# A change to a kernel

A Trainium2 kernel in Tile for eight cores. Each change is traced through the code before it is run; then its result is given, and at the end why.

## The reference

~~~python
import numpy as np
import jax
import jax.numpy as jnp
def _softmax(x, axis=-1):
    return jax.nn.softmax(x, axis=axis)
def _gelu(x):
    return jax.nn.gelu(x, approximate=True)
def _silu(x):
    return jax.nn.silu(x)
def _sigmoid(x):
    return jax.nn.sigmoid(x)
def _layernorm(x, axis=-1, eps=1e-05):
    m = jnp.mean(x, axis=axis, keepdims=True)
    v = jnp.var(x, axis=axis, keepdims=True)
    return (x - m) / jnp.sqrt(v + eps)
def _scatter_add(tgt, idx, src, axis=0):
    return tgt.at[idx].add(src)
def _segment_sum(src, seg, n):
    return jax.ops.segment_sum(src, seg, n)
kernel_name = 'mk_flamingo_gated_d1_seqx_r4_825e32'
def setup_float32(seed: int=0):
    np.random.seed(seed)
    _w = jnp.asarray
    def _rec_inputs():
        import jax
        import jax.numpy as jnp
        _rk = jax.random.key(0)
        x = 7.22e-05 + 1 * jax.random.normal(jax.random.fold_in(_rk, 1), (4, 512, 512), jnp.float32)
        _lenS = 512 - jax.random.randint(jax.random.fold_in(_rk, 7), (4,), 0, max(1, 512 // 4) + 1, jnp.int32)
        _lenS2 = 512 - jax.random.randint(jax.random.fold_in(_rk, 8), (4,), 0, max(1, 512 // 4) + 1, jnp.int32)
        _ctx_1024P = jax.random.normal(jax.random.fold_in(_rk, 11), (4, 16, 256), jnp.float32)
        _ctx_1024c = jax.random.dirichlet(jax.random.fold_in(_rk, 511), 0.3 * jnp.ones((16,), jnp.float32), (4, 512))
        _ctx_1024t = jnp.einsum('bsk,bkd->bsd', _ctx_1024c, _ctx_1024P)
        _ctx_1024t = _ctx_1024t * jax.lax.rsqrt(jnp.mean(jnp.square(_ctx_1024t)) + 1e-12) * 0.953939
        ctx_1024 = 2.81802e-05 + 1.00001 * (_ctx_1024t + 0.3 * jax.random.normal(jax.random.fold_in(_rk, 611), (4, 512, 256), jnp.float32))
        _g = jax.random.normal(jax.random.fold_in(_rk, 9001), (2, 1), jnp.float32)
        _g = jnp.sign(_g) * jnp.maximum(jnp.abs(_g), 1.0) + (_g == 0) * 1.0
        g_xattn = _g[0]
        g_ffn = _g[1]
        return (x, ctx_1024, g_xattn, g_ffn)
    x, ctx_1024, g_xattn, g_ffn = _rec_inputs()
    def _L0_xattn_setup():
        import jax, jax.numpy as jnp
        import numpy as np
        key = jax.random.key(0)
        ks = jax.random.split(key, 6)
        B, L, N, C, D = (8, 128, 512, 256, 128)
        return {'teacher_logits': jax.random.normal(ks[0], (B, L, N), dtype=jnp.float32), 'teacher_features': jax.random.normal(ks[1], (B, N, C), dtype=jnp.float32), 'Wq': jax.random.normal(ks[2], (D, C), dtype=jnp.float32) * (1.0 / np.sqrt(C)), 'bq': jnp.zeros((D,), dtype=jnp.float32), 'Wk': jax.random.normal(ks[3], (D, C), dtype=jnp.float32) * (1.0 / np.sqrt(C)), 'bk': jnp.zeros((D,), dtype=jnp.float32)}
    _L0_xattn_all = _L0_xattn_setup()
    _L0_xattn_in = {k: v for k, v in _L0_xattn_all.items() if k in ('Wq', 'bq', 'Wk', 'bk')}
    del _L0_xattn_all
    def _L0_ffn_setup():
        import jax, jax.numpy as jnp
        import numpy as np
        D_MODEL = 512
        D_EXPERT = 2048
        EPS = 1e-08
        def ternary_quant(w):
            scale = jnp.mean(jnp.abs(w)) + EPS
            q = jnp.clip(jnp.round(w / scale), -1.0, 1.0) * scale
            return w + jax.lax.stop_gradient(q - w)
        key = jax.random.key(0)
        k_x, k_up, k_gate, k_down = jax.random.split(key, 4)
        std_in = 1.0 / np.sqrt(D_MODEL)
        std_exp = 1.0 / np.sqrt(D_EXPERT)
        return {'x': jax.random.normal(k_x, (4, 512, D_MODEL), dtype=jnp.float32), 'W_up': jax.random.normal(k_up, (D_EXPERT, D_MODEL), dtype=jnp.float32) * std_in, 'W_gate': jax.random.normal(k_gate, (D_EXPERT, D_MODEL), dtype=jnp.float32) * std_in, 'W_down': jax.random.normal(k_down, (D_MODEL, D_EXPERT), dtype=jnp.float32) * std_exp}
    _L0_ffn_all = _L0_ffn_setup()
    _L0_ffn_in = {k: v for k, v in _L0_ffn_all.items() if k in ('W_up', 'W_gate', 'W_down')}
    del _L0_ffn_all
    return {'x': x, 'ctx_1024': ctx_1024, 'g_xattn': g_xattn, 'g_ffn': g_ffn, 'L0_xattn_Wq': _L0_xattn_in['Wq'], 'L0_xattn_bq': _L0_xattn_in['bq'], 'L0_xattn_Wk': _L0_xattn_in['Wk'], 'L0_xattn_bk': _L0_xattn_in['bk'], 'L0_ffn_W_up': _L0_ffn_in['W_up'], 'L0_ffn_W_gate': _L0_ffn_in['W_gate'], 'L0_ffn_W_down': _L0_ffn_in['W_down']}
def reference_float32(x, ctx_1024, g_xattn, g_ffn, L0_xattn_Wq, L0_xattn_bq, L0_xattn_Wk, L0_xattn_bk, L0_ffn_W_up, L0_ffn_W_gate, L0_ffn_W_down):
    import jax
    import jax.numpy as jnp
    def _L0_xattn_ref(teacher_logits, teacher_features, Wq, bq, Wk, bk):
        import jax, jax.numpy as jnp
        import numpy as np
        query = jnp.einsum('bnc,dc->bnd', teacher_features, Wq) + bq
        key = jnp.einsum('bnc,dc->bnd', teacher_features, Wk) + bk
        energy = jnp.einsum('bnd,bmd->bnm', query, key)
        attention = jax.nn.softmax(energy, axis=-1)
        x_m = jnp.einsum('bln,bmn->blm', teacher_logits, attention)
        return x_m
    def _L0_ffn_ref(x, W_up, W_gate, W_down):
        import jax, jax.numpy as jnp
        import numpy as np
        D_MODEL = 512
        D_EXPERT = 2048
        EPS = 1e-08
        def ternary_quant(w):
            scale = jnp.mean(jnp.abs(w)) + EPS
            q = jnp.clip(jnp.round(w / scale), -1.0, 1.0) * scale
            return w + jax.lax.stop_gradient(q - w)
        wu = ternary_quant(W_up)
        wg = ternary_quant(W_gate)
        wd = ternary_quant(W_down)
        up = jnp.einsum('bsd,ed->bse', x, wu)
        gate = jnp.einsum('bsd,ed->bse', x, wg)
        hidden = jax.nn.silu(up) * gate
        return jnp.einsum('bse,de->bsd', hidden, wd)
    x = x + jnp.tanh(g_xattn[0]) * _L0_xattn_ref(_layernorm(x, axis=-1), ctx_1024, L0_xattn_Wq, L0_xattn_bq, L0_xattn_Wk, L0_xattn_bk)
    x = x + jnp.tanh(g_ffn[0]) * _L0_ffn_ref(_layernorm(x, axis=-1), L0_ffn_W_up, L0_ffn_W_gate, L0_ffn_W_down)
    return x
_drawn_inputs = setup_float32
def setup_float32(seed=0):
    import zlib
    import numpy as np
    out = dict(_drawn_inputs(seed))
    spreads = {'L0_xattn_bq': (0.0, 0.1), 'L0_xattn_bk': (0.0, 0.1)}
    factors = {}
    for name, (base, spread) in spreads.items():
        noise = np.random.default_rng([zlib.crc32(name.encode()), seed]).standard_normal(out[name].shape)
        drawn = base * np.exp(spread * noise) if base else spread * noise
        out[name] = jnp.asarray(drawn.astype(out[name].dtype))
    for name, factor in factors.items():
        out[name] = (out[name] * factor).astype(out[name].dtype)
    return out
def setup_inputs():
    return {k: jnp.asarray(v).astype(jnp.bfloat16) for k, v in setup_float32(0).items()}
def reference(**inputs):
    out = reference_float32(**{k: v.astype(jnp.float32) for k, v in inputs.items()})
    return jax.tree.map(lambda v: v.astype(jnp.bfloat16), out)
~~~

## The kernel

This version passes the check below.

~~~python
import concourse.bass as bass
import concourse.tile as tile
from concourse import mybir
from concourse.libnrt import PhysicalAddress, get_dma_mask_from_physical, logical_to_physical_core_id
F32 = mybir.dt.float32
BF16 = mybir.dt.bfloat16
U16 = mybir.dt.uint16
ALU = mybir.AluOpType
ACT = mybir.ActivationFunctionType
AX = mybir.AxisListType
ET = mybir.EngineType
G8 = [list(range(8))]
NW = 2048 * 512
def input_shard_spec():
    b = ("core_a", "core_b")
    e = ("core_a", "core_b", "hbm")
    return {
        "x": (b, "hbm", None),
        "ctx_1024": (b, None, None),
        "L0_ffn_W_up": (e, None),
        "L0_ffn_W_gate": (e, None),
        "L0_ffn_W_down": (None, e),
    }
def kernel(tc, ins, outs):
    with (
        tc.sbuf_pool(name="sb", bufs=1) as sb,
        tc.psum_pool(name="ps", bufs=1) as pp,
        tc.manual_schedule(engines={ET.PE, ET.Activation, ET.DVE, ET.Pool, ET.SP}),
    ):
        _body(tc, ins, outs, sb, pp)
def _body(tc, ins, outs, sb, pp):
    nc = tc.nc
    V, S, PE = nc.vector, nc.scalar, nc.tensor
    out = outs[0][:, :, :].flatten_outer_dims()
    x_in = ins["x"][:, :, :].flatten_outer_dims()
    ctx_in = ins["ctx_1024"][:, :, :].flatten_outer_dims()
    def T(shape, dt, name):
        return sb.tile(shape, dt, name=name)
    def PB(k, shape, dt=F32):
        return pp.tile(shape, dt, name=f"bank{k}", tag=f"bank{k}")
    wraw = T([128, 3, 1024], BF16, "wraw")
    xs = T([128, 2, 512], BF16, "xs")
    cs = T([128, 4, 256], BF16, "cs")
    wqk = T([128, 2, 256], BF16, "wqk")
    bqk = T([128, 2], BF16, "bqk")
    gg = T([128, 2], BF16, "gg")
    nc.sync.dma_start(out=cs[:], in_=ctx_in.rearrange("(t p) c -> p t c", p=128))
    nc.sync.dma_start(out=wqk[:, 1], in_=ins["L0_xattn_Wk"][:, :])
    nc.sync.dma_start(out=wqk[:, 0], in_=ins["L0_xattn_Wq"][:, :])
    nc.sync.dma_start(out=wraw[:, 0].rearrange("p (j d) -> p j d", j=2), in_=ins["L0_ffn_W_up"][:, :].rearrange("(j p) d -> p j d", p=128))
    nc.sync.dma_start(out=bqk[:, 0:1], in_=ins["L0_xattn_bq"][:].unsqueeze(1))
    nc.sync.dma_start(out=bqk[:, 1:2], in_=ins["L0_xattn_bk"][:].unsqueeze(1))
    nc.sync.dma_start(out=xs[:], in_=x_in.rearrange("(t p) d -> p t d", p=128))
    nc.sync.dma_start(out=wraw[:, 1].rearrange("p (j d) -> p j d", j=2), in_=ins["L0_ffn_W_gate"][:, :].rearrange("(j p) d -> p j d", p=128))
    nc.sync.dma_start(out=gg[:, 0:1], in_=ins["g_xattn"][:].unsqueeze(0).to_broadcast([128, 1]))
    nc.sync.dma_start(out=gg[:, 1:2], in_=ins["g_ffn"][:].unsqueeze(0).to_broadcast([128, 1]))
    nc.sync.dma_start(out=wraw[:, 2].rearrange("p (t e) -> p t e", t=4), in_=ins["L0_ffn_W_down"][:, :].rearrange("(t p) e -> p t e", p=128))
    S.preload_act_table_set("natural_log_exp_and_others")
    stat_all = T([128, 8, 2], F32, "stat_all")
    stat_d = T([128, 8, 2], F32, "stat_d")
    w_all = [[T([128, 8, 4, 128], BF16, f"w_all{m}{j}") for j in range(2)] for m in range(2)]
    wd_all = [T([128, 8, 512], BF16, f"wd_all{j}") for j in range(2)]
    o_all = [T([128, 8, 256], BF16, f"o_all{k}") for k in range(4)]
    zw = T([128, 128], BF16, "zw")
    nc.vector.memset(zw[:], 0.0)
    with tc.collective(
        replica_groups=G8,
        shared_outs=[stat_all[:], stat_d[:]] + [w_all[m][j][:] for m in range(2) for j in range(2)] + [t[:] for t in wd_all] + [t[:] for t in o_all],
        sems=12,
    ) as cc:
        def bcast(k, dst, src, pat="R p f -> S p R f"):
            n = cc.remote_dma_broadcast_einops(dst, src, remote_sem=cc.sems[k], repeat=pat)
            cc.wait_inc(cc.sems[k], n, acquire=[dst])
        ident = T([128, 128], BF16, "ident")
        V.memset(ident[:], 1.0)
        nc.gpsimd.affine_select(out=ident[:], in_=ident[:], compare_op=ALU.is_equal, fill=0.0, base=0, pattern=[[-1, 128]], channel_multiplier=1)
        onesb = T([128, 128], BF16, "onesb")
        V.memset(onesb[:], 1.0)
        invd = T([128, 128], BF16, "invd")
        V.memset(invd[:], 1.0 / 512)
        ones = T([128, 128], F32, "ones")
        V.memset(ones[:], 1.0)
        pst = T([128, 4], F32, "pst")
        V.memset(pst[:], 0.0)
        c192 = T([128, 1], F32, "c192")
        V.memset(c192[:], 192.0)
        eps = T([128, 1], F32, "eps")
        V.memset(eps[:], 1e-5)
        wmp = PB(1, [128, 128])
        def warm(n, o=wmp[:]):
            for _ in range(n):
                PE.matmul(o, zw[:], zw[:], start=True, stop=True)
        warm(23)
        cT = T([128, 2, 512], BF16, "cT")
        pc = [PB(3, [128, 512], BF16), PB(4, [128, 512], BF16)]
        for c in range(2):
            for t in range(4):
                PE.transpose(pc[c][:, t * 128:(t + 1) * 128], cs[:, t, c * 128:(c + 1) * 128], ident[:])
        wqkT = T([128, 2, 2, 128], BF16, "wqkT")
        pw = [PB(2, [128, 2, 128], BF16), PB(7, [128, 2, 128], BF16)]
        for m in (1, 0):
            for c in range(2):
                PE.transpose(pw[m][:, c], wqk[:, m, c * 128:(c + 1) * 128], ident[:])
        S.copy(cT[:, 0], pc[0][:])
        V.tensor_copy(cT[:, 1], pc[1][:])
        S.copy(wqkT[:, 1], pw[1][:])
        V.tensor_copy(wqkT[:, 0], pw[0][:])
        bqf = T([128, 2], F32, "bqf")
        V.tensor_copy(bqf[:], bqk[:])
        tg = T([128, 2], F32, "tg")
        warm(6)
        B = [5, 6, 3, 4]
        qkT = T([128, 2, 512], BF16, "qkT")
        pq = [[PB(B[2 - 2 * m + n], [128, 256]) for n in range(2)] for m in range(2)]
        for m in (1, 0):
            for n in range(2):
                for c in range(2):
                    PE.matmul(pq[m][n][:], wqkT[:, m, c], cT[:, c, n * 256:(n + 1) * 256], start=(c == 0), stop=(c == 1))
        wabs = T([128, 3, 1024], U16, "wabs")
        wTp = [None] * 3
        def w_abs(m):
            V.tensor_scalar(out=wabs[:, m], in0=wraw[:, m].bitcast(U16), scalar1=0x7FFF, scalar2=None, op0=ALU.bitwise_and)
        def w_transpose(m, bank):
            wTp[m] = PB(bank, [128, 1024], BF16)
            for j in range(2):
                for t in range(4):
                    if m < 2:
                        src = wraw[:, m].rearrange("p (j d) -> p j d", j=2)[:, j, t * 128:(t + 1) * 128]
                    else:
                        src = wraw[:, 2].rearrange("p (t e) -> p t e", t=4)[:, t, j * 128:(j + 1) * 128]
                    PE.transpose(wTp[m][:, (j * 4 + t) * 128:(j * 4 + t + 1) * 128], src, ident[:])
        def w_sum(m):
            for k in range(8):
                PE.matmul(misc[:, m:m + 1], wabs[:, m, k * 128:(k + 1) * 128].bitcast(BF16), onesb[:, 0:1], start=(k == 0), stop=(k == 7))
        pxt = PB(2, [128, 4, 256], BF16)
        for t in range(2):
            for j in range(4):
                PE.transpose(pxt[:, j, t * 128:(t + 1) * 128], xs[:, t, j * 128:(j + 1) * 128], ident[:])
        w_abs(0)
        for m in (1, 0):
            S.activation(out=qkT[:, m, 0:256], in_=pq[m][0][:], func=ACT.Identity, bias=bqf[:, m:m + 1])
            V.tensor_scalar(out=qkT[:, m, 256:512], in0=pq[m][1][:], scalar1=bqf[:, m:m + 1], scalar2=None, op0=ALU.add)
        misc = PB(7, [128, 512])
        w_sum(0)
        S.activation(out=tg[:], in_=gg[:], func=ACT.Exp, scale=2.0)
        xT = T([128, 4, 256], BF16, "xT")
        S.copy(xT[:], pxt[:])
        w_abs(1)
        V.tensor_scalar(out=tg[:], in0=tg[:], scalar1=1.0, scalar2=None, op0=ALU.add)
        V.reciprocal(tg[:], tg[:])
        V.tensor_scalar(out=tg[:], in0=tg[:], scalar1=-2.0, scalar2=1.0, op0=ALU.mult, op1=ALU.add)
        warm(7)
        P = T([128, 4, 512], BF16, "P")
        PT = T([128, 4, 512], BF16, "PT")
        nmx = T([128, 4], F32, "nmx")
        Z = T([128, 4], F32, "Z")
        dc = T([128, 4], F32, "dc")
        dcb = T([128, 4], BF16, "dcb")
        D = T([128, 4, 128], BF16, "D")
        pe = [None] * 4
        def energy(i):
            pe[i] = PB(B[i], [128, 512])
            PE.matmul(pe[i][:], qkT[:, 0, i * 128:(i + 1) * 128], qkT[:, 1], start=True, stop=True)
        def rowmax(i):
            V.tensor_reduce(out=nmx[:, i:i + 1], in_=pe[i][:], axis=AX.X, op=ALU.max, negate=True)
        def expo(i):
            S.activation(out=P[:, i], in_=pe[i][:], func=ACT.Exp, bias=nmx[:, i:i + 1], accum_out=Z[:, i:i + 1])
        def recip(i):
            V.reciprocal(dc[:, i:i + 1], Z[:, i:i + 1])
        def diag(i):
            V.tensor_scalar(out=D[:, i], in0=ident[:], scalar1=dc[:, i:i + 1], scalar2=tg[:, 0:1], op0=ALU.mult, op1=ALU.mult)
            nc.gpsimd.tensor_scalar(out=dcb[:, i:i + 1], in0=dc[:, i:i + 1], scalar1=tg[:, 0:1], scalar2=1.0 / 512, op0=ALU.mult, op1=ALU.mult)
        def ptrans(i, pt):
            for j in range(4):
                PE.matmul(pt[:, j], P[:, i, j * 128:(j + 1) * 128], D[:, i], start=True, stop=True)
        def pcol(i):
            for j in range(4):
                PE.matmul(misc[:, 64 + j * 4 + i:65 + j * 4 + i], P[:, i, j * 128:(j + 1) * 128], dcb[:, i:i + 1], start=True, stop=True)
        def pevac(i, pt, eng):
            if eng is V:
                V.tensor_copy(PT[:, :, i * 128:(i + 1) * 128], pt[:])
            else:
                S.copy(PT[:, :, i * 128:(i + 1) * 128], pt[:])
        scl = T([128, 4], F32, "scl")
        inv = T([128, 4], F32, "inv")
        qa = [T([128, 512], BF16, f"qa{k}") for k in range(6)]
        qw = [T([128, 512], BF16, f"qw{k}") for k in range(6)]
        def q_round(m, j, eng):
            k = m * 2 + j
            src = wTp[m][:, j * 512:(j + 1) * 512]
            if eng is V:
                V.tensor_scalar(out=qa[k][:], in0=src, scalar1=inv[:, m:m + 1], scalar2=192.0, op0=ALU.mult, op1=ALU.add)
            else:
                S.activation(out=qa[k][:], in_=src, func=ACT.Identity, scale=inv[:, m:m + 1], bias=c192[:])
        def q_clip(m, j):
            k = m * 2 + j
            V.tensor_scalar(out=qa[k][:], in0=qa[k][:], scalar1=193.0, scalar2=191.0, op0=ALU.min, op1=ALU.max)
        def q_send(m, j):
            k = m * 2 + j
            V.tensor_scalar(out=qw[k][:], in0=qa[k][:], scalar1=192.0, scalar2=None, op0=ALU.subtract)
            dst = wd_all[j][:] if m == 2 else w_all[m][j][:].rearrange("p r t e -> p r (t e)")
            bcast(2 + k, dst, qw[k][:])
        def pt_bank(i):
            return PB(B[i], [128, 4, 128])
        energy(0)
        energy(1)
        w_sum(1)
        energy(2)
        energy(3)
        w_transpose(0, 0)
        w_transpose(1, 1)
        rowmax(0)
        V.tensor_copy(pst[:, 0:2], misc[:, 0:2])
        bcast(0, stat_all[:], pst[:, 0:2])
        for i in range(1, 4):
            rowmax(i)
        for i in range(4):
            expo(i)
        gram = PB(2, [128, 2, 128])
        for t in range(2):
            for j in range(4):
                c = xT[:, j, t * 128:(t + 1) * 128]
                PE.matmul(gram[:, t], c, c, start=(j == 0), stop=(j == 3))
        PE.matmul(misc[:, 8:24], ones[:], stat_all[:].rearrange("p r f -> p (r f)"), start=True, stop=True)
        for t in range(2):
            for j in range(4):
                PE.matmul(misc[:, 128 + t:129 + t], xT[:, j, t * 128:(t + 1) * 128], invd[:, 0:1], start=(j == 0), stop=(j == 3))
        pts = [pt_bank(0)]
        warm(8, pts[0][:, 0])
        mx = T([128, 2], F32, "mx")
        mxb = T([128, 2], BF16, "mxb")
        xx = T([128, 128], F32, "xx")
        ssq = T([128, 2], F32, "ssq")
        var = T([128, 2], F32, "var")
        lv = T([128, 2], F32, "lv")
        sd = T([128, 2], F32, "sd")
        R1 = T([128, 2], F32, "R1")
        e2 = T([128, 2], F32, "e2")
        ml = T([128, 2], F32, "ml")
        Ds = T([128, 2, 128], BF16, "Ds")
        De = T([128, 2, 128], BF16, "De")
        V.tensor_reduce(out=scl[:, 0:2], in_=misc[:, 8:24].rearrange("p (r f) -> p f r", r=8), axis=AX.X, op=ALU.add)
        recip(0)
        V.tensor_scalar(out=scl[:, 0:2], in0=scl[:, 0:2], scalar1=1.0 / NW, scalar2=1e-8, op0=ALU.mult, op1=ALU.add)
        diag(0)
        V.reciprocal(inv[:, 0:2], scl[:, 0:2])
        recip(1)
        ptrans(0, pts[0])
        V.tensor_copy(mx[:], misc[:, 128:130])
        q_round(0, 0, V)
        diag(1)
        q_clip(0, 0)
        recip(2)
        q_send(0, 0)
        pts.append(pt_bank(1))
        warm(6, pts[1][:, 0])
        ptrans(1, pts[1])
        diag(2)
        for t in range(2):
            V.tensor_tensor_reduce(out=xx[:], in0=gram[:, t], in1=ident[:], scale=1.0, scalar=0.0, op0=ALU.mult, op1=ALU.add, accum_out=ssq[:, t:t + 1])
        pts.append(pt_bank(2))
        warm(6, pts[2][:, 0])
        ptrans(2, pts[2])
        V.tensor_tensor(out=var[:], in0=mx[:], in1=mx[:], op=ALU.mult)
        recip(3)
        V.scalar_tensor_tensor(out=var[:], in0=ssq[:], scalar=1.0 / 512, in1=var[:], op0=ALU.mult, op1=ALU.subtract)
        diag(3)
        V.tensor_copy(mxb[:], mx[:])
        pevac(0, pts[0], S)
        pevac(1, pts[1], S)
        S.activation(out=lv[:], in_=var[:], func=ACT.Ln, bias=eps[:])
        S.activation(out=sd[:], in_=lv[:], func=ACT.Exp, scale=0.5)
        pevac(2, pts[2], V)
        x2T = [None] * 4
        def xmix(i):
            x2T[i] = PB(B[i], [128, 256])
            for j in range(4):
                PE.matmul(x2T[i][:], PT[:, j, i * 128:(i + 1) * 128], xT[:, j], start=(j == 0), stop=False)
        def xadd(i):
            for t in range(2):
                PE.matmul(x2T[i][:, t * 128:(t + 1) * 128], xs[:, t, i * 128:(i + 1) * 128], Ds[:, t], start=False, stop=(t == 1))
        xmix(0)
        pts.append(pt_bank(3))
        ptrans(3, pts[3])
        pevac(3, pts[3], S)
        for i in range(4):
            pcol(i)
        for t in range(2):
            V.tensor_scalar(out=Ds[:, t], in0=ident[:], scalar1=sd[:, t:t + 1], scalar2=None, op0=ALU.mult)
        abb = T([128, 4], BF16, "abb")
        with nc.allow_low_precision("bf16 like the probabilities themselves"):
            V.tensor_reduce(out=abb[:], in_=misc[:, 64:80].rearrange("p (j i) -> p j i", i=4), axis=AX.X, op=ALU.add)
        q_round(1, 0, V)
        V.tensor_scalar(out=e2[:], in0=var[:], scalar1=1e-5, scalar2=1e-5, op0=ALU.add, op1=ALU.mult)
        q_clip(1, 0)
        w_abs(2)
        q_send(1, 0)
        q_round(0, 1, V)
        xmix(1)
        pM = misc[:, 256:512]
        for j in range(4):
            PE.matmul(pM, abb[:, j:j + 1].to_broadcast([128, 128]), xT[:, j], start=(j == 0), stop=False)
        for t in range(2):
            PE.matmul(pM[:, t * 128:(t + 1) * 128], mxb[:, t:t + 1].to_broadcast([128, 128]), Ds[:, t], start=False, stop=(t == 1))
        mean = T([128, 256], F32, "mean")
        S.copy(mean[:], pM)
        xadd(0)
        xadd(1)
        xmix(2)
        xadd(2)
        xmix(3)
        xadd(3)
        w_sum(2)
        hT = T([128, 4, 256], BF16, "hT")
        sq = T([128, 4, 256], BF16, "sq")
        for i in range(4):
            V.tensor_tensor(out=hT[:, i], in0=x2T[i][:], in1=mean[:], op=ALU.subtract)
            S.activation(out=sq[:, i], in_=hT[:, i], func=ACT.Square)
        S.activation(out=R1[:], in_=lv[:], func=ACT.Exp, scale=-0.5)
        for t in range(2):
            V.tensor_scalar(out=De[:, t], in0=ident[:], scalar1=e2[:, t:t + 1], scalar2=None, op0=ALU.mult)
        V.tensor_copy(pst[:, 2:3], misc[:, 2:3])
        bcast(1, stat_d[:], pst[:, 2:4])
        V.tensor_scalar(out=ml[:], in0=mx[:], scalar1=tg[:, 0:1], scalar2=None, op0=ALU.mult)
        q_clip(0, 1)
        q_round(1, 1, V)
        q_send(0, 1)
        q_clip(1, 1)
        q_send(1, 1)
        def proj(m, j, r2, bank):
            b = PB(bank, [128, 2, 256])
            for u in range(2):
                for t in range(4):
                    PE.matmul(b[:, u], w_all[m][j][:, r2 * 2 + u, t], hT[:, t], start=(t == 0), stop=(t == 3))
            return b
        ups = [PB(2, [128, 2, 256]), PB(B[0], [128, 2, 256])]
        for u in range(2):
            for t in range(4):
                for r2 in range(2):
                    PE.matmul(ups[r2][:, u], w_all[0][0][:, r2 * 2 + u, t], hT[:, t], start=(t == 0), stop=(t == 3))
        pv = PB(7, [128, 512])
        for j in range(4):
            PE.matmul(pv[:, 0:256], invd[:], sq[:, j], start=(j == 0), stop=False)
        for t in range(2):
            PE.matmul(pv[:, t * 128:(t + 1) * 128], onesb[:], De[:, t], start=False, stop=(t == 1))
        for t in range(2):
            for j in range(4):
                PE.matmul(pv[:, 256 + t:257 + t], sq[:, j, t * 128:(t + 1) * 128], invd[:, 0:1], start=(j == 0), stop=False)
            PE.matmul(pv[:, 256 + t:257 + t], De[:, t], onesb[:, 0:1], start=False, stop=True)
            for j in range(4):
                PE.matmul(pv[:, 258 + t:259 + t], xT[:, j, t * 128:(t + 1) * 128], abb[:, j:j + 1], start=(j == 0), stop=(j == 3))
        Rx = T([128, 258], F32, "Rx")
        R = Rx[:, 0:256]
        Rl = Rx[:, 256:258]
        S.activation(out=Rx[:], in_=pv[:, 0:258], func=ACT.Ln)
        S.activation(out=Rx[:], in_=Rx[:], func=ACT.Exp, scale=-0.5)
        S.preload_act_table_set("silu_and_others")
        V.tensor_tensor(out=ml[:], in0=pv[:, 258:260], in1=ml[:], op=ALU.subtract)
        V.tensor_tensor(out=ml[:], in0=ml[:], in1=R1[:], op=ALU.mult)
        V.tensor_tensor(out=ml[:], in0=ml[:], in1=mx[:], op=ALU.add)
        hid = T([128, 2, 8, 256], BF16, "hid")
        def flat(a):
            return a.rearrange("p a b -> p (a b)")
        def upscale(pu):
            su = sb.tile([128, 2, 256], F32, name="su", tag="su", bufs=3)
            V.tensor_tensor(out=su[:], in0=pu[:], in1=R.unsqueeze(1).to_broadcast([128, 2, 256]), op=ALU.mult)
            sl = sb.tile([128, 512], F32, name="sl", tag="sl", bufs=4)
            S.activation(out=sl[:], in_=flat(su[:]), func=ACT.Silu, scale=scl[:, 0:1])
            return sl
        def gated(j, r2, sl, pg):
            V.tensor_tensor(out=flat(hid[:, j, r2 * 2:r2 * 2 + 2]), in0=sl[:], in1=flat(pg[:]), op=ALU.mult)
        ups.append(proj(0, 0, 2, B[1]))
        ups.append(proj(0, 0, 3, B[2]))
        w_transpose(2, 0)
        sls = [upscale(u) for u in ups[:3]]
        gs = [proj(1, 0, 0, B[3])]
        gated(0, 0, sls[0], gs[0])
        sls.append(upscale(ups[3]))
        gs.append(proj(1, 0, 1, 1))
        gated(0, 1, sls[1], gs[1])
        gs.append(proj(1, 0, 2, 2))
        gated(0, 2, sls[2], gs[2])
        PE.matmul(pv[:, 272:288], ones[:], stat_d[:].rearrange("p r f -> p (r f)"), start=True, stop=True)
        V.tensor_reduce(out=scl[:, 2:3], in_=pv[:, 272:288].rearrange("p (r f) -> p f r", r=8)[:, 0:1], axis=AX.X, op=ALU.add)
        V.tensor_scalar(out=scl[:, 2:3], in0=scl[:, 2:3], scalar1=1.0 / NW, scalar2=1e-8, op0=ALU.mult, op1=ALU.add)
        V.reciprocal(inv[:, 2:3], scl[:, 2:3])
        for j in range(2):
            q_round(2, j, V)
            q_clip(2, j)
            q_send(2, j)
        gs.append(proj(1, 0, 3, B[0]))
        gated(0, 3, sls[3], gs[3])
        cf = T([128, 2], F32, "cf")
        V.tensor_scalar(out=cf[:], in0=Rl, scalar1=scl[:, 1:2], scalar2=scl[:, 2:3], op0=ALU.mult, op1=ALU.mult)
        V.tensor_scalar(out=cf[:], in0=cf[:], scalar1=tg[:, 1:2], scalar2=None, op0=ALU.mult)
        pu = proj(0, 1, 0, B[1])
        sl = upscale(pu)
        pg = proj(1, 1, 0, B[2])
        gated(1, 0, sl, pg)
        x2 = T([128, 2, 512], F32, "x2")
        ph = PB(7, [128, 2, 512], BF16)
        for t in range(2):
            for i in range(4):
                PE.transpose(ph[:, t, i * 128:(i + 1) * 128], hT[:, i, t * 128:(t + 1) * 128], ident[:])
        for t in range(2):
            S.activation(out=x2[:, t], in_=ph[:, t], func=ACT.Identity, scale=R1[:, t:t + 1], bias=ml[:, t:t + 1])
        order = [B[3], 1, 2, B[0], 0, B[1]]
        for r2 in range(1, 4):
            pu = proj(0, 1, r2, order[2 * r2 - 2])
            sl = upscale(pu)
            pg = proj(1, 1, r2, order[2 * r2 - 1])
            gated(1, r2, sl, pg)
        om = T([128, 2, 512], BF16, "om")
        for t in range(2):
            for c in range(2):
                po = PB([B[2], B[3], 1, 2][t * 2 + c], [128, 256])
                cc_ = slice(c * 256, (c + 1) * 256)
                for j in range(2):
                    for r in range(8):
                        PE.matmul(po[:], hid[:, j, r, t * 128:(t + 1) * 128], wd_all[j][:, r, cc_], start=(j == 0 and r == 0), stop=(j == 1 and r == 7))
                V.scalar_tensor_tensor(out=om[:, t, cc_], in0=po[:], scalar=cf[:, t:t + 1], in1=x2[:, t, cc_], op0=ALU.mult, op1=ALU.add)
        outv = out.rearrange("(r t p) d -> t p r d", r=8, t=2)
        for arm in tc.SwitchCoreId([ET.Pool, ET.SP], n=256):
            rank = arm.logical % 8
            phys = [logical_to_physical_core_id(arm.logical - rank + r, arm.node_id_4, trn_type="TRN2") for r in range(8)]
            dst = PhysicalAddress.from_phys(phys[0])
            mask = [get_dma_mask_from_physical(p, phys[0]) for p in phys]
            total = sum(bin(m).count("1") for m in mask[1:])
            for t in range(2):
                for c in range(2):
                    cc_ = slice(c * 256, (c + 1) * 256)
                    k = t * 2 + c
                    if rank:
                        cc.remote_dma(
                            o_all[k][:, rank],
                            om[:, t, cc_],
                            remote_sem=cc.sems[8 + k],
                            pid=dst.pnc,
                            routing_id=dst.rid,
                            dma_engine_mask=mask[rank],
                        )
                    else:
                        nc.sync.dma_start(out=outv[t][:, 0, cc_], in_=om[:, t, cc_])
                        cc.wait_inc(cc.sems[8 + k], total, acquire=[o_all[k][:]])
                        nc.sync.dma_start(out=outv[t][:, 1:8, cc_], in_=o_all[k][:, 1:8])
~~~

## The check

Each version is built for the chip and then run in the instruction-level simulator with its race detector on. The run must end, and the outputs must be finite and agree with the reference within bounds. A version can fail by a data race, a semaphore race, a deadlock, NaN or inf, wrong values, a read of memory that it has not written, or a refusal by the build. The simulator fills memory that was never written with NaN and refuses most reads of bytes that still belong to an earlier tile. Tile gives a tile its slot at its first write; tiles of one tag take their slots in the order in which the code first writes them, while other ready work may be reordered; a deadlock over slots is found when the kernel is built.

## Change 1, to the kernel above

~~~diff
--- before.py
+++ after.py
@@ -60,13 +60,13 @@
     stat_d = T([128, 8, 2], F32, "stat_d")
     w_all = [[T([128, 8, 4, 128], BF16, f"w_all{m}{j}") for j in range(2)] for m in range(2)]
     wd_all = [T([128, 8, 512], BF16, f"wd_all{j}") for j in range(2)]
-    o_all = [T([128, 8, 256], BF16, f"o_all{k}") for k in range(4)]
+    o_all = [T([128, 8, n], BF16, f"o_all{k}") for k, n in enumerate((256, 256, 256, 128, 128))]
     zw = T([128, 128], BF16, "zw")
     nc.vector.memset(zw[:], 0.0)
     with tc.collective(
         replica_groups=G8,
         shared_outs=[stat_all[:], stat_d[:]] + [w_all[m][j][:] for m in range(2) for j in range(2)] + [t[:] for t in wd_all] + [t[:] for t in o_all],
-        sems=12,
+        sems=13,
     ) as cc:
         def bcast(k, dst, src, pat="R p f -> S p R f"):
             n = cc.remote_dma_broadcast_einops(dst, src, remote_sem=cc.sems[k], repeat=pat)
@@ -129,27 +129,30 @@
                     else:
                         src = wraw[:, 2].rearrange("p (t e) -> p t e", t=4)[:, t, j * 128:(j + 1) * 128]
                     PE.transpose(wTp[m][:, (j * 4 + t) * 128:(j * 4 + t + 1) * 128], src, ident[:])
-        def w_sum(m):
+        def w_sum(m, o=None):
+            o = misc[:, m:m + 1] if o is None else o
             for k in range(8):
-                PE.matmul(misc[:, m:m + 1], wabs[:, m, k * 128:(k + 1) * 128].bitcast(BF16), onesb[:, 0:1], start=(k == 0), stop=(k == 7))
+                PE.matmul(o, wabs[:, m, k * 128:(k + 1) * 128].bitcast(BF16), onesb[:, 0:1], start=(k == 0), stop=(k == 7))
         pxt = PB(2, [128, 4, 256], BF16)
         for t in range(2):
             for j in range(4):
                 PE.transpose(pxt[:, j, t * 128:(t + 1) * 128], xs[:, t, j * 128:(j + 1) * 128], ident[:])
         w_abs(0)
+        misc = PB(7, [128, 512])
+        w_sum(0)
         for m in (1, 0):
             S.activation(out=qkT[:, m, 0:256], in_=pq[m][0][:], func=ACT.Identity, bias=bqf[:, m:m + 1])
             V.tensor_scalar(out=qkT[:, m, 256:512], in0=pq[m][1][:], scalar1=bqf[:, m:m + 1], scalar2=None, op0=ALU.add)
-        misc = PB(7, [128, 512])
-        w_sum(0)
+            if m == 1:
+                w_abs(1)
+                w_sum(1)
         S.activation(out=tg[:], in_=gg[:], func=ACT.Exp, scale=2.0)
         xT = T([128, 4, 256], BF16, "xT")
         S.copy(xT[:], pxt[:])
-        w_abs(1)
         V.tensor_scalar(out=tg[:], in0=tg[:], scalar1=1.0, scalar2=None, op0=ALU.add)
+        V.tensor_copy(pst[:, 0:2], misc[:, 0:2])
+        bcast(0, stat_all[:], pst[:, 0:2])
         V.reciprocal(tg[:], tg[:])
-        V.tensor_scalar(out=tg[:], in0=tg[:], scalar1=-2.0, scalar2=1.0, op0=ALU.mult, op1=ALU.add)
-        warm(7)
         P = T([128, 4, 512], BF16, "P")
         PT = T([128, 4, 512], BF16, "PT")
         nmx = T([128, 4], F32, "nmx")
@@ -202,34 +205,9 @@
             bcast(2 + k, dst, qw[k][:])
         def pt_bank(i):
             return PB(B[i], [128, 4, 128])
-        energy(0)
-        energy(1)
-        w_sum(1)
-        energy(2)
-        energy(3)
-        w_transpose(0, 0)
-        w_transpose(1, 1)
-        rowmax(0)
-        V.tensor_copy(pst[:, 0:2], misc[:, 0:2])
-        bcast(0, stat_all[:], pst[:, 0:2])
-        for i in range(1, 4):
-            rowmax(i)
-        for i in range(4):
-            expo(i)
-        gram = PB(2, [128, 2, 128])
-        for t in range(2):
-            for j in range(4):
-                c = xT[:, j, t * 128:(t + 1) * 128]
-                PE.matmul(gram[:, t], c, c, start=(j == 0), stop=(j == 3))
-        PE.matmul(misc[:, 8:24], ones[:], stat_all[:].rearrange("p r f -> p (r f)"), start=True, stop=True)
-        for t in range(2):
-            for j in range(4):
-                PE.matmul(misc[:, 128 + t:129 + t], xT[:, j, t * 128:(t + 1) * 128], invd[:, 0:1], start=(j == 0), stop=(j == 3))
-        pts = [pt_bank(0)]
-        warm(8, pts[0][:, 0])
         mx = T([128, 2], F32, "mx")
         mxb = T([128, 2], BF16, "mxb")
-        xx = T([128, 128], F32, "xx")
+        xx = T([128, 2, 128], F32, "xx")
         ssq = T([128, 2], F32, "ssq")
         var = T([128, 2], F32, "var")
         lv = T([128, 2], F32, "lv")
@@ -239,38 +217,60 @@
         ml = T([128, 2], F32, "ml")
         Ds = T([128, 2, 128], BF16, "Ds")
         De = T([128, 2, 128], BF16, "De")
+        for i in range(4):
+            energy(i)
+        w_transpose(0, 0)
+        w_transpose(1, 1)
+        rowmax(0)
+        V.tensor_scalar(out=tg[:], in0=tg[:], scalar1=-2.0, scalar2=1.0, op0=ALU.mult, op1=ALU.add)
+        PE.matmul(misc[:, 8:24], ones[:], stat_all[:].rearrange("p r f -> p (r f)"), start=True, stop=True)
+        rowmax(1)
         V.tensor_reduce(out=scl[:, 0:2], in_=misc[:, 8:24].rearrange("p (r f) -> p f r", r=8), axis=AX.X, op=ALU.add)
+        rowmax(2)
+        V.tensor_scalar(out=scl[:, 0:2], in0=scl[:, 0:2], scalar1=1.0 / NW, scalar2=1e-8, op0=ALU.mult, op1=ALU.add)
+        for i in range(3):
+            expo(i)
         recip(0)
-        V.tensor_scalar(out=scl[:, 0:2], in0=scl[:, 0:2], scalar1=1.0 / NW, scalar2=1e-8, op0=ALU.mult, op1=ALU.add)
+        rowmax(3)
+        V.reciprocal(inv[:, 0:2], scl[:, 0:2])
         diag(0)
-        V.reciprocal(inv[:, 0:2], scl[:, 0:2])
         recip(1)
+        expo(3)
+        gram = PB(2, [128, 2, 128])
+        for t in range(2):
+            for j in range(4):
+                c = xT[:, j, t * 128:(t + 1) * 128]
+                PE.matmul(gram[:, t], c, c, start=(j == 0), stop=(j == 3))
+        for t in range(2):
+            for j in range(4):
+                PE.matmul(misc[:, 128 + t:129 + t], xT[:, j, t * 128:(t + 1) * 128], invd[:, 0:1], start=(j == 0), stop=(j == 3))
+        pts = [pt_bank(0)]
+        warm(4, pts[0][:, 0])
         ptrans(0, pts[0])
-        V.tensor_copy(mx[:], misc[:, 128:130])
+        pevac(0, pts[0], S)
         q_round(0, 0, V)
         diag(1)
+        pts.append(pt_bank(1))
+        warm(4, pts[1][:, 0])
+        ptrans(1, pts[1])
+        pevac(1, pts[1], S)
         q_clip(0, 0)
         recip(2)
+        V.tensor_copy(mx[:], misc[:, 128:130])
         q_send(0, 0)
-        pts.append(pt_bank(1))
-        warm(6, pts[1][:, 0])
-        ptrans(1, pts[1])
         diag(2)
-        for t in range(2):
-            V.tensor_tensor_reduce(out=xx[:], in0=gram[:, t], in1=ident[:], scale=1.0, scalar=0.0, op0=ALU.mult, op1=ALU.add, accum_out=ssq[:, t:t + 1])
         pts.append(pt_bank(2))
-        warm(6, pts[2][:, 0])
         ptrans(2, pts[2])
+        recip(3)
+        V.tensor_tensor_reduce(out=xx[:, 0], in0=gram[:, 0], in1=ident[:], scale=1.0, scalar=0.0, op0=ALU.mult, op1=ALU.add, accum_out=ssq[:, 0:1])
+        diag(3)
+        V.tensor_tensor_reduce(out=xx[:, 1], in0=gram[:, 1], in1=ident[:], scale=1.0, scalar=0.0, op0=ALU.mult, op1=ALU.add, accum_out=ssq[:, 1:2])
         V.tensor_tensor(out=var[:], in0=mx[:], in1=mx[:], op=ALU.mult)
-        recip(3)
+        V.tensor_copy(mxb[:], mx[:])
         V.scalar_tensor_tensor(out=var[:], in0=ssq[:], scalar=1.0 / 512, in1=var[:], op0=ALU.mult, op1=ALU.subtract)
-        diag(3)
-        V.tensor_copy(mxb[:], mx[:])
-        pevac(0, pts[0], S)
-        pevac(1, pts[1], S)
+        pevac(2, pts[2], S)
         S.activation(out=lv[:], in_=var[:], func=ACT.Ln, bias=eps[:])
         S.activation(out=sd[:], in_=lv[:], func=ACT.Exp, scale=0.5)
-        pevac(2, pts[2], V)
         x2T = [None] * 4
         def xmix(i):
             x2T[i] = PB(B[i], [128, 256])
@@ -283,20 +283,19 @@
         pts.append(pt_bank(3))
         ptrans(3, pts[3])
         pevac(3, pts[3], S)
+        xmix(1)
         for i in range(4):
             pcol(i)
+        q_round(1, 0, V)
         for t in range(2):
             V.tensor_scalar(out=Ds[:, t], in0=ident[:], scalar1=sd[:, t:t + 1], scalar2=None, op0=ALU.mult)
         abb = T([128, 4], BF16, "abb")
         with nc.allow_low_precision("bf16 like the probabilities themselves"):
             V.tensor_reduce(out=abb[:], in_=misc[:, 64:80].rearrange("p (j i) -> p j i", i=4), axis=AX.X, op=ALU.add)
-        q_round(1, 0, V)
+        q_clip(1, 0)
         V.tensor_scalar(out=e2[:], in0=var[:], scalar1=1e-5, scalar2=1e-5, op0=ALU.add, op1=ALU.mult)
-        q_clip(1, 0)
-        w_abs(2)
         q_send(1, 0)
-        q_round(0, 1, V)
-        xmix(1)
+        xmix(2)
         pM = misc[:, 256:512]
         for j in range(4):
             PE.matmul(pM, abb[:, j:j + 1].to_broadcast([128, 128]), xT[:, j], start=(j == 0), stop=False)
@@ -304,29 +303,23 @@
             PE.matmul(pM[:, t * 128:(t + 1) * 128], mxb[:, t:t + 1].to_broadcast([128, 128]), Ds[:, t], start=False, stop=(t == 1))
         mean = T([128, 256], F32, "mean")
         S.copy(mean[:], pM)
-        xadd(0)
-        xadd(1)
-        xmix(2)
-        xadd(2)
+        for i in range(3):
+            xadd(i)
         xmix(3)
         xadd(3)
-        w_sum(2)
         hT = T([128, 4, 256], BF16, "hT")
         sq = T([128, 4, 256], BF16, "sq")
+        for t in range(2):
+            V.tensor_scalar(out=De[:, t], in0=ident[:], scalar1=e2[:, t:t + 1], scalar2=None, op0=ALU.mult)
         for i in range(4):
             V.tensor_tensor(out=hT[:, i], in0=x2T[i][:], in1=mean[:], op=ALU.subtract)
             S.activation(out=sq[:, i], in_=hT[:, i], func=ACT.Square)
         S.activation(out=R1[:], in_=lv[:], func=ACT.Exp, scale=-0.5)
-        for t in range(2):
-            V.tensor_scalar(out=De[:, t], in0=ident[:], scalar1=e2[:, t:t + 1], scalar2=None, op0=ALU.mult)
-        V.tensor_copy(pst[:, 2:3], misc[:, 2:3])
-        bcast(1, stat_d[:], pst[:, 2:4])
+        w_abs(2)
+        q_round(0, 1, V)
         V.tensor_scalar(out=ml[:], in0=mx[:], scalar1=tg[:, 0:1], scalar2=None, op0=ALU.mult)
         q_clip(0, 1)
         q_round(1, 1, V)
-        q_send(0, 1)
-        q_clip(1, 1)
-        q_send(1, 1)
         def proj(m, j, r2, bank):
             b = PB(bank, [128, 2, 256])
             for u in range(2):
@@ -347,6 +340,12 @@
             for j in range(4):
                 PE.matmul(pv[:, 256 + t:257 + t], sq[:, j, t * 128:(t + 1) * 128], invd[:, 0:1], start=(j == 0), stop=False)
             PE.matmul(pv[:, 256 + t:257 + t], De[:, t], onesb[:, 0:1], start=False, stop=True)
+        w_sum(2, pv[:, 264:265])
+        V.tensor_copy(pst[:, 2:3], pv[:, 264:265])
+        bcast(1, stat_d[:], pst[:, 2:4])
+        q_send(0, 1)
+        q_clip(1, 1)
+        for t in range(2):
             for j in range(4):
                 PE.matmul(pv[:, 258 + t:259 + t], xT[:, j, t * 128:(t + 1) * 128], abb[:, j:j + 1], start=(j == 0), stop=(j == 3))
         Rx = T([128, 258], F32, "Rx")
@@ -358,6 +357,7 @@
         V.tensor_tensor(out=ml[:], in0=pv[:, 258:260], in1=ml[:], op=ALU.subtract)
         V.tensor_tensor(out=ml[:], in0=ml[:], in1=R1[:], op=ALU.mult)
         V.tensor_tensor(out=ml[:], in0=ml[:], in1=mx[:], op=ALU.add)
+        q_send(1, 1)
         hid = T([128, 2, 8, 256], BF16, "hid")
         def flat(a):
             return a.rearrange("p a b -> p (a b)")
@@ -380,6 +380,10 @@
         gated(0, 1, sls[1], gs[1])
         gs.append(proj(1, 0, 2, 2))
         gated(0, 2, sls[2], gs[2])
+        gs.append(proj(1, 0, 3, B[0]))
+        pu = [proj(0, 1, 0, B[1])]
+        sl = [upscale(pu[0])]
+        gated(0, 3, sls[3], gs[3])
         PE.matmul(pv[:, 272:288], ones[:], stat_d[:].rearrange("p r f -> p (r f)"), start=True, stop=True)
         V.tensor_reduce(out=scl[:, 2:3], in_=pv[:, 272:288].rearrange("p (r f) -> p f r", r=8)[:, 0:1], axis=AX.X, op=ALU.add)
         V.tensor_scalar(out=scl[:, 2:3], in0=scl[:, 2:3], scalar1=1.0 / NW, scalar2=1e-8, op0=ALU.mult, op1=ALU.add)
@@ -388,16 +392,11 @@
             q_round(2, j, V)
             q_clip(2, j)
             q_send(2, j)
-        gs.append(proj(1, 0, 3, B[0]))
-        gated(0, 3, sls[3], gs[3])
         cf = T([128, 2], F32, "cf")
         V.tensor_scalar(out=cf[:], in0=Rl, scalar1=scl[:, 1:2], scalar2=scl[:, 2:3], op0=ALU.mult, op1=ALU.mult)
         V.tensor_scalar(out=cf[:], in0=cf[:], scalar1=tg[:, 1:2], scalar2=None, op0=ALU.mult)
-        pu = proj(0, 1, 0, B[1])
-        sl = upscale(pu)
-        pg = proj(1, 1, 0, B[2])
-        gated(1, 0, sl, pg)
         x2 = T([128, 2, 512], F32, "x2")
+        pg = [proj(1, 1, 0, B[2])]
         ph = PB(7, [128, 2, 512], BF16)
         for t in range(2):
             for i in range(4):
@@ -406,19 +405,19 @@
             S.activation(out=x2[:, t], in_=ph[:, t], func=ACT.Identity, scale=R1[:, t:t + 1], bias=ml[:, t:t + 1])
         order = [B[3], 1, 2, B[0], 0, B[1]]
         for r2 in range(1, 4):
-            pu = proj(0, 1, r2, order[2 * r2 - 2])
-            sl = upscale(pu)
-            pg = proj(1, 1, r2, order[2 * r2 - 1])
-            gated(1, r2, sl, pg)
+            pu.append(proj(0, 1, r2, order[2 * r2 - 2]))
+            sl.append(upscale(pu[r2]))
+            gated(1, r2 - 1, sl[r2 - 1], pg[r2 - 1])
+            pg.append(proj(1, 1, r2, order[2 * r2 - 1]))
+        gated(1, 3, sl[3], pg[3])
         om = T([128, 2, 512], BF16, "om")
-        for t in range(2):
-            for c in range(2):
-                po = PB([B[2], B[3], 1, 2][t * 2 + c], [128, 256])
-                cc_ = slice(c * 256, (c + 1) * 256)
-                for j in range(2):
-                    for r in range(8):
-                        PE.matmul(po[:], hid[:, j, r, t * 128:(t + 1) * 128], wd_all[j][:, r, cc_], start=(j == 0 and r == 0), stop=(j == 1 and r == 7))
-                V.scalar_tensor_tensor(out=om[:, t, cc_], in0=po[:], scalar=cf[:, t:t + 1], in1=x2[:, t, cc_], op0=ALU.mult, op1=ALU.add)
+        pieces = [(0, 0, 256), (0, 256, 512), (1, 0, 256), (1, 256, 384), (1, 384, 512)]
+        for k, (t, lo, hi) in enumerate(pieces):
+            po = PB([B[2], B[3], 1, 2, B[0]][k], [128, hi - lo])
+            for j in range(2):
+                for r in range(8):
+                    PE.matmul(po[:], hid[:, j, r, t * 128:(t + 1) * 128], wd_all[j][:, r, lo:hi], start=(j == 0 and r == 0), stop=(j == 1 and r == 7))
+            V.scalar_tensor_tensor(out=om[:, t, lo:hi], in0=po[:], scalar=cf[:, t:t + 1], in1=x2[:, t, lo:hi], op0=ALU.mult, op1=ALU.add)
         outv = out.rearrange("(r t p) d -> t p r d", r=8, t=2)
         for arm in tc.SwitchCoreId([ET.Pool, ET.SP], n=256):
             rank = arm.logical % 8
@@ -426,20 +425,17 @@
             dst = PhysicalAddress.from_phys(phys[0])
             mask = [get_dma_mask_from_physical(p, phys[0]) for p in phys]
             total = sum(bin(m).count("1") for m in mask[1:])
-            for t in range(2):
-                for c in range(2):
-                    cc_ = slice(c * 256, (c + 1) * 256)
-                    k = t * 2 + c
-                    if rank:
-                        cc.remote_dma(
-                            o_all[k][:, rank],
-                            om[:, t, cc_],
-                            remote_sem=cc.sems[8 + k],
-                            pid=dst.pnc,
-                            routing_id=dst.rid,
-                            dma_engine_mask=mask[rank],
-                        )
-                    else:
-                        nc.sync.dma_start(out=outv[t][:, 0, cc_], in_=om[:, t, cc_])
-                        cc.wait_inc(cc.sems[8 + k], total, acquire=[o_all[k][:]])
-                        nc.sync.dma_start(out=outv[t][:, 1:8, cc_], in_=o_all[k][:, 1:8])
+            for k, (t, lo, hi) in enumerate(pieces):
+                if rank:
+                    cc.remote_dma(
+                        o_all[k][:, rank],
+                        om[:, t, lo:hi],
+                        remote_sem=cc.sems[8 + k],
+                        pid=dst.pnc,
+                        routing_id=dst.rid,
+                        dma_engine_mask=mask[rank],
+                    )
+                else:
+                    nc.sync.dma_start(out=outv[t][:, 0, lo:hi], in_=om[:, t, lo:hi])
+                    cc.wait_inc(cc.sems[8 + k], total, acquire=[o_all[k][:]])
+                    nc.sync.dma_start(out=outv[t][:, 1:8, lo:hi], in_=o_all[k][:, 1:8])
~~~

### Trace

1. The hunks, in order.
   - `o_all` becomes five tiles (256, 256, 256, 128, 128 columns), and `sems` goes from 12 to 13.
   - `w_sum` gains an output argument. `misc` (bank 7), `w_sum(0)`, `w_abs(1)` and `w_sum(1)` move up among the qkT evacuations. The pst copy and `bcast(0)` move up. The last `tg` step moves down and `warm(7)` goes.
   - The softmax block (energy, rowmax, expo, recip, diag, ptrans, gram, means) is reordered over banks 5, 6, 3, 4, 2 and 7. `xx` becomes [128, 2, 128].
   - `xmix(1)` and `xmix(2)` move earlier. `De` moves before `hT`, and `w_abs(2)` moves after it.
   - `w_sum(2)` now writes `pv[:, 264:265]`. `bcast(1)`, `q_send(0, 1)` and `q_send(1, 1)` move later.
   - The FFN tail is software-pipelined through lists `pu`, `sl` and `pg`.
   - The output goes in five pieces.

2. `o_all` and the semaphores. SBUF per partition was 4·8·256·2 = 16384 bytes; it is now 3·4096 + 2·2048 = 16384, and `xx` adds 512. Piece k uses `cc.sems[8 + k]`, up to index 12 of 13. `bcast` uses 0, 1 and 2 to 7, so each index has one kind of increment. For k = 3 the source `om[:, 1, 256:384]` has 128 columns, and so does `o_all[3][:, rank]`. For k = 4 the range 384:512 matches as well. The five ranges tile 2 × 512 without overlap. Rank 0 waits for `total`, the mask bits of ranks 1 to 7, and each of those ranks sends once per piece. It reads only rows 1:8, which those ranks wrote. Counts and shapes agree.

3. Early bank 7. `pw[1]` held it, and its reader `S.copy(wqkT[:, 1], ...)` precedes every new write. Does `w_sum(0)` read unwritten `wabs`? `w_abs(0)` stands just before it, and `w_abs(1)` stands inside the m == 1 trip before `w_sum(1)`. On PE the order is w_sum(0), w_sum(1), energy; on DVE it is w_abs(0), qkT for m = 1, w_abs(1), qkT for m = 0. No PE instruction ahead of w_sum(1) needs a later DVE one. The `start` of w_sum(1) clears the bank's bits but not the data, as the Trainium skill's PSUM page states, so column 0's finished sum survives for `pst[:, 0:2]`.

4. `tg` gets +1, reciprocal, and then `-2·x + 1` after `rowmax(0)`, all on DVE. Its first consumer is `diag(0)`, later on DVE, and the Pool `dcb` operation follows that in code. The value is still 1 − 2/(e^{2g}+1).

5. The stat exchange. `bcast(0)` precedes the PE matmul into `misc[:, 8:24]`, and DVE waits for that in the `scl` reduce after rowmax(1). Can cores wait on each other? Each core's send needs w_sum(0), w_sum(1) and the pst copy, none of which comes after the wait. `wTp` and the energies also precede it. No cycle.

6. Softmax slots, with B = [5, 6, 3, 4].
   - pe[0] in bank 5 is read by rowmax(0) and expo(0); pts[0] follows.
   - `recip(0)` stands on DVE before `rowmax(3)` and needs expo(0), which is on ACT before expo(3), so ACT does not need rowmax(3) first.
   - pts[1] (bank 6) needs expo(1) and diag(1), pts[2] (bank 3) needs expo(2) and diag(2), and pts[3] (bank 4) needs expo(3) and diag(3).
   - DVE reaches diag(1) after q_round(0, 0), which needs bank 0 and `inv`, both earlier.
   - pevac(0) and pevac(1) on ACT stand behind expo(3), whose rowmax(3) needs only energy(3).
   - The four warm matmuls write pts[0][:, 0] and pts[1][:, 0], which ptrans overwrites with start=True.

   No tile of a bank is first written ahead of the read that frees it.

7. Statistics. `mx` is copied after the PE means into columns 128:130 and before `var` and `mxb`. gram's two readers use separate rows of `xx`, and `ssq` has both columns before the subtract. `lv`, `sd`, `Ds`, then `e2` and `De` each follow their producers.

8. Open accumulation groups. xmix(0), (1) and (2) sit open in banks 5, 6 and 3 while pcol and pM run in bank 7 and ptrans(3) in bank 4. Does any start fall in an open group's bank? xmix(3) takes bank 4 after pevac(3); xadd uses start=False in its own bank. pcol's starts hit bank 7 when no group there is open, and abb's read precedes pM's use of `abb`. No clear lands inside an open group.

9. `w_sum(2, pv[:, 264:265])`. Its start clears bank 7's bits. The groups 0:256 and 256:258 have had their last accumulating write; 258:260 opens afterwards with its own start. `wabs[:, 2]` was written by w_abs(2) before. Column 264 lies outside 0:260 and 272:288. DVE copies 264 while PE has 258 and 259 next: one tile, one bank, and Tile serializes that pair of engines. DVE waits here for PE, which waits for w_all[0][0], sent by q_send(0, 0) on every core well before. w_all[1][0] was sent before too.

10. Delayed sends. q_send(0, 1) precedes the 258 read on DVE; its first PE reader is proj(0, 1, 0). q_send(1, 1) follows `ml`, and its first reader is proj(1, 1, 0). The `ml` wait needs only PE work before both. qa[1] and qa[3] are clipped before their sends.

11. Tail slots.
    - gs[3] in bank 5 waits for upscale of ups[1], and pu[0] in bank 6 for upscale of ups[2]; both precede on DVE.
    - The fifth `sl` takes sls[0]'s slot, freed by gated(0, 0). The sixth needs gated(0, 1), the seventh gated(0, 2) and the eighth gated(0, 3), each earlier than its upscale. `su` has three slots, each freed by its Silu.
    - pg[0] in bank 3 follows upscale(ups[3]).
    - r2 = 1: pu in bank 4 after gated(0, 0), pg in 1 after gated(0, 1).
    - r2 = 2: bank 2 after gated(0, 2), 5 after gated(0, 3).
    - r2 = 3: bank 0 after q_round(2, 1), 6 after upscale(pu[0]).
    - The pieces take 3 after gated(1, 0), 4 after upscale(pu[1]), 1 after gated(1, 1), 2 after upscale(pu[2]) and 5 after gated(1, 2).

    `ph` takes bank 7 after the 272:288 reduce. All hid rows come from gated with the matching index.

12. Weighing. No new operand breaks an engine rule: Pool touches SBUF only, and each matmul output stays in one bank. The riskiest new access is `w_sum(2)` inside `pv`, closed by `pv[:, 256 + t:257 + t]` finishing above it and by the fresh `start=(j == 0)` on 258. The forecast is a pass.

Verdict before the run: it passes the check (chance of passing: 87 in 100).

### Result

The version passed the check.

## Why change 1 passed

A near version gave wrong values:

~~~text
AssertionError: relative error 1.038934e+00 > 2e-2
assert 1.0389337540060644 < 0.02
~~~

From that version to this one:

~~~diff
--- before.py
+++ after.py
@@ -154,5 +154,4 @@
         bcast(0, stat_all[:], pst[:, 0:2])
         V.reciprocal(tg[:], tg[:])
-        V.tensor_scalar(out=tg[:], in0=tg[:], scalar1=-2.0, scalar2=1.0, op0=ALU.mult, op1=ALU.add)
         P = T([128, 4, 512], BF16, "P")
         PT = T([128, 4, 512], BF16, "PT")
~~~

The place where the near version broke is the gate `tg`. The change deletes `V.tensor_scalar(out=tg[:], in0=tg[:], scalar1=-2.0, scalar2=1.0, op0=ALU.mult, op1=ALU.add)` after the reciprocal and puts the same line after `rowmax(0)`. It must run exactly once: tanh(g) = 1 − 2/(e^{2g}+1) is an affine map of the reciprocal r.

The near version still had the early line. The printed difference to the passing version is that one deletion, so with the later copy also present the map ran twice: −2(1 − 2r) + 1 = 4r − 1 = 1 − 2·tanh(g). Both `tg[:, 0:1]`, used in `diag`, `dcb` and `ml`, and `tg[:, 1:2]`, used in `cf`, then carry a finite but wrong gate. That fits "relative error 1.038934e+00 > 2e-2" and no race or NaN report: every access stayed ordered.

In the passing version the sole remaining copy precedes `diag(0)`, the first consumer, so all consumers read tanh(g). The rule, one application of a read-modify-write step, comes from the code and the reference's `jnp.tanh`.

On a chip. No chip run of this version is shown, and a pass in the simulator leaves that open.

The trace in hindsight. The forecast was right. Step 4 decided it: it followed `tg` through +1, reciprocal and one `-2·x + 1`, ahead of `diag(0)`, and stated the formula 1 − 2/(e^{2g}+1), which is the value the near version lost. Recounted: 4·8·256·2 = 16384 bytes and 3·4096 + 2·2048 = 16384; `xx` grows by 512 bytes; semaphore indices reach 12 of 13; the tail's bank order 4, 1, 2, 5, 0, 6 matches `order`. Two details of the trace are wrong, without effect on the forecast. Step 6 counts four warm matmuls, but `warm(4, pts[0][:, 0])` and `warm(4, pts[1][:, 0])` make eight. Step 8 has all three groups open throughout: only xmix(0) is open during ptrans(3), only xmix(0) and xmix(1) during pcol, and all three only while pM runs; its conclusion that no start falls in an open group's bank still holds. Step 12 named `w_sum(2)` inside `pv` as the riskiest access, while the near run's error came from `tg`. The pass settles the doubts over bank 7 groups, slots and the delayed sends for the simulator only.

To carry over. When a reordering moves an in-place update such as `tg = -2·tg + 1`, check that the old copy is deleted and that exactly one copy stands before the first consumer; a duplicate is ordered, finite and wrong.
